# A change to a kernel

A Trainium2 kernel in raw Bass. Each change is traced through the code before it is run; then its result is given, and at the end why.

## The inputs

From the reference program:

~~~python
kernel_name = 'mk_xattn_ffn_d4_seqx_r8_e48c22'
~~~

The reference program's inputs, by name, type and shape:

~~~text
x: float32 [128, 64, 128]
ctx_1024: float32 [128, 64, 128]
mask_Bx1xSxS2_ff0: float32 [128, 1, 64, 64]
mask_SxS2_bk1: bool [64, 64]
L0_xattn_w_q: float32 [128, 128]
L0_xattn_w_k: float32 [128, 128]
L0_xattn_w_v: float32 [128, 128]
L0_xattn_w_o: float32 [128, 128]
L0_ffn_W: float32 [128, 128]
L0_ffn_Wp: float32 [32, 128]
L0_ffn_bp: float32 [32]
L0_ffn_sim: float32 [32, 4]
L0_ffn_temp: float32 [1]
L0_ffn_Wd0: float32 [1, 128]
L0_ffn_Wu0: float32 [128, 1]
L0_ffn_Wd1: float32 [2, 128]
L0_ffn_Wu1: float32 [128, 2]
L0_ffn_Wd2: float32 [4, 128]
L0_ffn_Wu2: float32 [128, 4]
L0_ffn_Wd3: float32 [8, 128]
L0_ffn_Wu3: float32 [128, 8]
L1_xattn_Wq: float32 [128, 128]
L1_xattn_Wk: float32 [128, 128]
L1_xattn_Wv: float32 [128, 128]
L1_xattn_bv: float32 [128]
L1_xattn_Wo: float32 [128, 128]
L1_xattn_bo: float32 [128]
L1_ffn_gate_w: float32 [16, 128]
L1_ffn_w1: float32 [16, 128, 64]
L1_ffn_w3: float32 [16, 128, 64]
L1_ffn_w2: float32 [16, 64, 128]
L2_xattn_wo_w: float32 [128, 128]
L2_xattn_wo_b: float32 [128]
L2_ffn_W_r: float32 [128, 128]
L2_ffn_W_k: float32 [128, 128]
L2_ffn_W_v: float32 [128, 128]
L2_ffn_mu_r: float32 [128]
L2_ffn_mu_k: float32 [128]
L3_xattn_Wq: float32 [128, 128]
L3_xattn_bq: float32 [128]
L3_xattn_Wk: float32 [128, 128]
L3_xattn_bk: float32 [128]
L3_xattn_Wv: float32 [128, 128]
L3_xattn_bv: float32 [128]
L3_xattn_Wo: float32 [128, 128]
L3_xattn_bo: float32 [128]
L3_ffn_wqkv: float32 [2, 128, 1536]
L3_ffn_q_scale: float32 [2, 64]
L3_ffn_k_scale: float32 [2, 64]
L3_ffn_wo: float32 [2, 512, 128]
L3_ffn_ln_g: float32 [2, 128]
L3_ffn_ln_b: float32 [2, 128]
L3_ffn_w1: float32 [2, 128, 682]
L3_ffn_b1: float32 [2, 682]
L3_ffn_w2: float32 [2, 341, 128]
L3_ffn_b2: float32 [2, 128]
~~~

## The kernel

This version passes the check below. Parts that the changes do not touch are left out, as marked.

~~~python
from contextlib import ExitStack
import numpy as np
import concourse.bass as bass
from concourse import mybir
F32 = mybir.dt.float32
ACT = mybir.ActivationFunctionType
ALU = mybir.AluOpType
AX = mybir.AxisListType.X
P = 128
S = 64
NSEQ = 128
TILES = NSEQ * S // P
GT = 4
GROUPS = TILES // GT
GTOK = GT * P
GSEQ = GTOK // S
HEADS = 16
HD = P // HEADS
PAIRS = HEADS // 2
RG = 2
RH = HEADS // RG
RP = P // RG
VC = HD + 1
# ... lines 24 to 31 left out
LHEADS, LD, LPAIRS = 8, 64, 4
INNER = LHEADS * LD
HALF = LD // 2
DEPTH = 2
HID = 341
HC = [(c * P, min(P, HID - c * P)) for c in range((HID + P - 1) // P)]
GROUP_SIGNALS = """
gated_v biased fetched qk_copied p_scaled bias_added a_in_psum added blended bn_done c_loaded chain damped exp_ready expo_ready g_in_psum gated
gates_in_psum gates_ready gates_t_ready gelu_done hidden_in_psum k_in_psum k_placed
kt_ready l_newton l_root l_squared ln_ready logit_ready lv_in_psum m_loaded max_ready
mixed newton norm_ready norms o_ready ot_in_psum ot_ready picked products pt_ready pt_low
q_in_psum qk_in_psum qk_turned qt_ready r0_ready rec_ready relu_done r_in_psum root_steps rotated
route_in_psum router_copied scored shift_loaded shifted sig silu_done squared summed carried
sums_ready times_up top_ready turned unit v_copied v_done v_even v_in_psum v_odd var_ready
weighted x_norm_ready xt_in_psum xt_ready y_done y_ready""".split()
NEG = -(2.0 ** 100)
class Signal:
    def __init__(self, sem):
        self.sem, self.base, self.per, self.ahead = sem, 0, 0, 0
    def opens(self, per, ahead=0):
        self.per, self.ahead = per, ahead
    def closes(self, groups):
        self.base += self.per * groups + self.ahead
        self.per = self.ahead = 0
    def at(self, g, k):
        return g * self.per + (self.base + k)
def build_program(nc, w, x_in, ctx_t, mask_l2, mask_l3, out):
    with ExitStack() as ctx:
        def sb(name, shape, dt=F32):
            return ctx.enter_context(nc.sbuf_tensor(name, shape, dt))
        signals = {}
        def signal(name, per=0, ahead=0):
            if name not in signals:
                assert per == 0 or name in GROUP_SIGNALS, name
                signals[name] = Signal(ctx.enter_context(nc.semaphore(name)))
            signals[name].opens(per, ahead)
            return signals[name]
        def close_stage(groups=GROUPS):
# ... lines 70 to 77 left out
        attn_w = {n: sb("w_" + n, [P, P]) for n in (
            "L0_q", "L0_k", "L0_v", "L0_o", "L1_q", "L1_k", "L1_v", "L1_o", "L2_o",
            "L3_q", "L3_k", "L3_v", "L3_o")}
        row_bias = {n: sb("b_" + n, [P, P]) for n in ("L1_o", "L2_o", "L3_o")}
        col_bias = {n: sb("b_" + n, [P, 1]) for n in ("L1_v", "L3_v", "L3_q", "L3_k")}
# ... lines 83 to 87 left out
        kblk = [sb(f"kblk{i}", [P, RH, GTOK]) for i in range(2)]
# ... lines 89 to 93 left out
        x_norm_t = sb("x_norm_t", [P, GTOK])
# ... lines 95 to 110 left out
        wide = [t[:, :, :].rearrange("p a b -> p (a b)")[:, i * GTOK:(i + 1) * GTOK]
# ... lines 112 to 153 left out
        ps_o = ctx.enter_context(nc.psum_tensor("ps_o", [P, 512], F32))
        ps_pj = ctx.enter_context(nc.psum_tensor("ps_pj", [P, 512], F32))
        carried = signal("carried", GT)
        loaded = signal("loaded")
        loaded_late = signal("loaded_late")
        zeroed = signal("zeroed")
        marked = signal("marked")
        drawn = signal("drawn")
        blanked = [signal("blanked0"), signal("blanked1")]
        picks_32 = probs[0][:, :, :].rearrange("p h k -> p (h k)")
# ... lines 164 to 170 stand in the diff
        late_loads += [(w_low[n][:, :], w["low_" + n]) for n in ("W", "Wp", "sim", "bp", "temp")]
        late_loads += [(w_route[:, 0:PROJ], w["low_WpT"]), (w_route[:, PROJ + NLR:ROUTE], w["low_Wd"]),
                       (w_up[0:RSUM, :], w["low_Wu"]), (w_gate[:, :], w["moe_gate"]), (w_1[:, :, :], w["moe_1"]),
                       (w_3[:, :, :], w["moe_3"]), (w_2[:, :, :], w["moe_2"])]
        late_loads += [(w_mix[n][:, :], w["mix_" + n]) for n in "rkv"]
        late_loads += [(mu[n][:, :], w["mu_" + n]) for n in "rk"]
        late_loads += [(rot_base[:, :, :], w["rot"]), (rot_scale[:, :, :, :], w["rot_scale"])]
        for l in range(DEPTH):
            late_loads += [(w_qkv[l][:, :], w["wqkv"][l]), (w_lo[l][:, :, :], w["lo"][l]),
# ... lines 180 to 182 left out
        def zero_keys_and_values(eng, i):
            blank = blanked[i]
            eng.memset(v2[i][:, :, :, :, :], 0.0).then_inc(blank.sem, 1)
            for j in range(2):
                eng.wait_ge(blank.sem, 1 + j)
# ... lines 188 to 204 stand in the diff
                    dve.memset(row_bias[n][:, :], 0.0).then_inc(zeroed.sem, 1)
                dve.memset(ones[:, :], 1.0).then_inc(zeroed.sem, 1)
                dve.memset(minus_half[:, :], -0.5).then_inc(marked.sem, 1)
                dve.memset(w_up[:, :], 0.0).then_inc(zeroed.sem, 1)
                dve.memset(gates[:, :, :], 0.0).then_inc(zeroed.sem, 1)
                zero_keys_and_values(dve, 0)
                for part_, s in zip(x_chunks, x_loaded):
                    dve.wait_ge(s.sem, 16)
                    for t in range(part_.start, part_.stop):
                        dve.bn_stats(stats_all[:, t, :], x[:, t, :]).then_inc(carried.sem, 1)
                dve.wait_ge(loaded.sem, 16 * len(loads))
                dve.tensor_scalar(masks["L3"][:, :], mask_l3_in[:, :], -NEG, NEG, ALU.mult, ALU.add)\
                   .then_inc(marked.sem, 1)
                dve.wait_ge(drawn.sem, 14)
                for to, of in ((ident_16, ident), (masks["L1"], mask_l1_sb), (masks["causal"], causal)):
                    dve.tensor_copy(to[:, :], of[:, :]).then_inc(marked.sem, 1)
                dve.tensor_copy(pick_expert[:, :, :].rearrange("p c i -> p (c i)"), picks_32).then_inc(marked.sem, 1)
            @block.gpsimd
            def _(pool):
                zero_keys_and_values(pool, 1)
                pool.wait_ge(blanked[1].sem, 4)
# ... lines 226 to 229 left out
                pool.affine_select(out=ident[:, :], in_=ident[:, :], compare_op=ALU.not_equal, fill=1.0,
                                   base=0, pattern=[[-1, P]], channel_multiplier=1).then_inc(drawn.sem, 1)
                pool.wait_ge(drawn.sem, 2)
                pool.memset(mask_l1_sb[:, :], 0.0).then_inc(drawn.sem, 1)
                for b in range(2):
                    rows = mask_l1_sb[b * S:(b + 1) * S, :]
                    pool.wait_ge(drawn.sem, 3 + 2 * b)
                    pool.affine_select(out=rows, in_=rows, compare_op=ALU.is_gt, fill=NEG,
                                       base=0, pattern=[[-1, S]], channel_multiplier=1)\
# ... lines 239 to 243 left out
                for b in range(2):
                    rows = causal[b * S:(b + 1) * S, :]
                    pool.wait_ge(drawn.sem, 8 + b)
                    pool.affine_select(out=rows, in_=rows, compare_op=ALU.is_ge, fill=NEG,
                                       base=0, pattern=[[-1, S]], channel_multiplier=1)\
# ... lines 249 to 253 left out
                for k in range(3):
                    pool.affine_select(out=picks, in_=picks, compare_op=ALU.not_equal, fill=1.0, base=-EXPERTS * k,
                                       pattern=[[-2, EC], [-1, 2], [0, INTER]], channel_multiplier=1)\
# ... lines 257 to 262 stand in the diff
        pe_turn = signal("pe_turn")
        bn_done = signal("bn_done")
        var_ready = signal("var_ready")
# ... lines 266 to 269 left out
        xt_in_psum = signal("xt_in_psum")
        xt_ready = signal("xt_ready")
        added = signal("added")
        chain_all = signal("chain_all")
        roots_all = signal("roots_all")
        def open_front(added_per, norm=True, root_on_pool=False, carry=False):
            for s, per in ((xt_in_psum, 1), (xt_ready, 1), (added, added_per)):
# ... lines 277 to 289 left out
        def tile_stats(dve, g, u, shifted=None):
            rows = tile_of(g, u) if shifted is None else shifted[:, u, :]
            dve.bn_stats(bn[:, u, :], rows).then_inc(bn_done.sem, 1)
# ... lines 293 to 296 left out
        def variance(dve, g):
            dve.wait_ge(bn_done.sem, bn_done.at(g, GT))
            dve.tensor_tensor(mean[:, :], bn[:, :, 1], bn[:, :, 4], ALU.add).then_inc(bn_done.sem, 1)
            dve.tensor_tensor(mean_gap[:, :], bn[:, :, 1], bn[:, :, 4], ALU.subtract)\
               .then_inc(bn_done.sem, 1)
            dve.tensor_tensor(dev[:, :], bn[:, :, 2], bn[:, :, 5], ALU.add).then_inc(bn_done.sem, 1)
            dve.wait_ge(bn_done.sem, bn_done.at(g, GT + 3))
            dve.tensor_scalar(mean[:, :], mean[:, :], 0.5, None, ALU.mult).then_inc(bn_done.sem, 1)
# ... lines 305 to 371 left out
        def root_act(act, g):
# ... lines 373 to 376 left out
            act.activation(r0[:, :], var_log[:, :], ACT.Exp, scale=-0.5).then_inc(r0_ready.sem, 1)
# ... lines 378 to 401 left out
        def has(g):
            return not isinstance(g, int) or 0 <= g < GROUPS
        def wait_past(eng, s, g, k):
# ... lines 405 to 411 stand in the diff
            masked = mask_per_seq is not None
            open_front(GT, norm=False, carry=True)
            c_loaded = signal("c_loaded", 16)
            m_loaded = signal("m_loaded", 64 if masked else 0)
            k_placed = signal("k_placed", 16 * HEADS)
            k_in_psum = signal("k_in_psum", 1 if project else 0)
            kt_ready = signal("kt_ready", 1 if project else 0)
# ... lines 419 to 421 left out
            q_in_psum = signal("q_in_psum", 1 if project else 0)
            qt_ready = signal("qt_ready", 1 if project else 0)
# ... lines 424 to 426 left out
            exp_ready = signal("exp_ready", GT)
# ... lines 428 to 435 left out
            bias_added = signal("bias_added", 1 if bv is not None else 0)
            bias_made = signal("bias_made_" + name)
            q_signal = qt_ready if project else xt_ready
# ... lines 439 to 444 stand in the diff
                @block.sync
                def _(sp):
                    def load(g, par):
                        wait_past(sp, v_in_psum, g - 1, 0)
                        sp.sem_inc(sp_turn.sem, 1)
                        wait_past(sp, c_loaded, g, 0)
                        sp.sem_inc(sp_turn.sem, 1)
                        src = ctx_t[:, bass.ds(g * GTOK, GTOK)].rearrange("p (b k) -> p b k", k=S)
                        sp.dma_start(ci[par][:, :, 0, :], src).then_inc(c_loaded.sem, 16)
                        if masked:
                            wait_past(sp, scored, g - 1, 0)
                            sp.sem_inc(sp_turn.sem, 1)
                            wait_past(sp, m_loaded, g, 0)
                            sp.sem_inc(sp_turn.sem, 1)
                            for c in range(RG):
                                for b in range(2):
                                    sp.dma_start(mask2[par][c * S:(c + 1) * S, :, b, :],
                                                 mask_per_seq[b * S:(b + 1) * S, bass.ds(g * GT, GT), :])\
                                      .then_inc(m_loaded.sem, 16)
                    def place_keys(g, par):
                        if project:
                            sp.wait_ge(kt_ready.sem, kt_ready.at(g, 1))
                            sp.sem_inc(sp_turn.sem, 1)
                        else:
                            sp.wait_ge(c_loaded.sem, c_loaded.at(g, 16))
                            sp.sem_inc(sp_turn.sem, 1)
                            wait_past(sp, k_placed, g, 0)
                            sp.sem_inc(sp_turn.sem, 1)
                        wait_past(sp, scored, g - 1, 0)
                        sp.sem_inc(sp_turn.sem, 1)
                        src = k_t[:, :] if project else ci[par][:, :, 0, :]
                        for h in range(HEADS):
                            rows = slice(h * HD, (h + 1) * HD)
                            dst = kblk[par][rows, h % RH, :]
                            if not project:
                                dst = dst.rearrange("p (b k) -> p b k", k=S)
                            sp.dma_start(dst, src[rows]).then_inc(k_placed.sem, 16)
                    def body(g, par):
                        if has(g + 2):
                            if not project:
# ... lines 485 to 494 stand in the diff
                        pool.wait_ge(x_norm_ready.sem, x_norm_ready.at(g, GT))
                        pool.sem_inc(pool_turn.sem, 1)
                        rows = x[:, bass.ds(g * GT, GT), :]
                        pool.tensor_tensor(rows, rows, out_bias[name][:, :].unsqueeze(1).broadcast_to([P, GT, P]),
                                           ALU.add).then_inc(bias_added.sem, 1)
                    pool.wait_ge(bias_made.sem, 3)
                    run_pipeline(pool, body, 0)
                @block.vector
                def _(dve):
                    def values_even(g, par):
                        dve.wait_ge(v_in_psum.sem, v_in_psum.at(g, 1))
                        wait_past(dve, summed, g - 1, 0)
                        src = ps_pj[0:S, :].rearrange("p (b r d) -> p b r d", b=GSEQ, d=HD)
                        dve.tensor_copy(v2[par][0:S, :, :, 0, 0:HD], src).then_inc(v_even.sem, 1)
# ... lines 509 to 517 left out
                    def divide(g, u):
# ... lines 519 to 522 left out
                        dve.reciprocal(inverse, accumulated[:, :, HD]).then_inc(rec_ready.sem, 1)
# ... lines 524 to 527 left out
                    def add_residual(g, u):
                        if u == 0 and bv is not None:
                            dve.wait_ge(bias_added.sem, bias_added.at(g, 1))
# ... lines 531 to 533 left out
                        if relu:
                            dve.scalar_tensor_tensor(out=rows, in0=projected, scalar=0.0, in1=rows, op0=ALU.max,
                                                     op1=ALU.add).then_inc(added.sem, 1)
# ... lines 537 to 587 left out
                    if bv is not None:
                        dve.tensor_copy(o[:, :, :].rearrange("p h d -> p (h d)"), bv[:, 0:1].broadcast_to([P, P]))\
                           .then_inc(bias_made.sem, 1)
                    run_pipeline(dve, body, 2)
                @block.scalar
# ... lines 593 to 599 stand in the diff
                        if bk is None:
                            act.activation(k_t[:, :], ps_pj[:, :], ACT.Copy).then_inc(kt_ready.sem, 1)
                        else:
                            act.activation(k_t[:, :], ps_pj[:, :], ACT.Identity, bias=bk[:, 0:1])\
                               .then_inc(kt_ready.sem, 1)
                    def values_odd(g, par):
                        act.wait_ge(v_in_psum.sem, v_in_psum.at(g, 1))
                        wait_past(act, summed, g - 1, 0)
                        src = ps_pj[S:P, :].rearrange("p (b r d) -> p b r d", b=GSEQ, d=HD)
                        act.activation(v2[par][S:P, :, :, 1, 0:HD], src, ACT.Copy).then_inc(v_odd.sem, 1)
                    def x_transposed(g, par):
                        act.wait_ge(xt_in_psum.sem, xt_in_psum.at(g, 1))
                        if project:
                            wait_past(act, q_in_psum, g, 0)
                            act.activation(x_norm_t[:, :], ps_pj[:, :], ACT.Copy).then_inc(xt_ready.sem, 1)
                        else:
                            wait_past(act, scored, g - 1, 0)
                            act.activation(q_t[par][:, :], ps_pj[:, :], ACT.Copy).then_inc(xt_ready.sem, 1)
                    def queries(g, par):
# ... lines 619 to 622 left out
                        if bq is None:
                            act.activation(q_t[par][:, :], ps_pj[:, :], ACT.Copy).then_inc(qt_ready.sem, 1)
# ... lines 625 to 627 left out
                    def exponentials(g, u):
                        act.wait_ge(shifted.sem, shifted.at(g, u + 1))
                        p = probs[u % 2][:, :, :]
                        act.activation(p, p, ACT.Exp, scale=scale).then_inc(exp_ready.sem, 1)
                    def copy_turned(g, u):
                        act.wait_ge(turned.sem, turned.at(g, u + 1))
                        wait_past(act, summed, g, u)
                        act.activation(probs_t[:, :, :], ps_pt[:, :, :].rearrange("p a (r t) -> p (a r) t", t=P),
                                       ACT.Copy).then_inc(pt_ready.sem, 1)
                    def o_transposed(g, u):
                        act.wait_ge(ot_in_psum.sem, ot_in_psum.at(g, u + 1))
                        wait_past(act, y_ready, g, u)
                        act.activation(o_t[:, :], ps_pt[:, 0, 0:P], ACT.Copy).then_inc(ot_ready.sem, 1)
# ... lines 641 to 671 left out
                    if bv is not None:
                        act.wait_ge(bias_made.sem, 2)
                        act.activation(out_bias[name][:, :], projected, ACT.Copy).then_inc(bias_made.sem, 1)
                    run_pipeline(act, body, 2)
# ... lines 676 to 681 stand in the diff
                            pe.wait_ge(c_loaded.sem, c_loaded.at(g, 16))
                            pe.matmul(ps_pj[:, :], wk[:, :], ci[par][:, :, 0, :], start=True, stop=True)\
                              .then_inc(k_in_psum.sem, 1)
                    def turn_x(g):
                        if project:
                            pe.wait_ge(kt_ready.sem, kt_ready.at(g, 1))
                        transpose_x(pe, g)
                    def project_q(g):
                        if not project:
                            return
                        pe.wait_ge(xt_ready.sem, xt_ready.at(g, 1))
                        pe.matmul(ps_pj[:, :], wq[:, :], x_norm_t[:, :], start=True, stop=True)\
                          .then_inc(q_in_psum.sem, 1)
                    def project_v(g, par):
                        pe.wait_ge(c_loaded.sem, c_loaded.at(g, 16))
# ... lines 697 to 702 left out
                    def scores(g, u, par):
                        if u == 0:
                            pe.wait_ge(q_signal.sem, q_signal.at(g, 1))
                            pe.wait_ge(k_placed.sem, k_placed.at(g, 16 * HEADS))
# ... lines 707 to 710 left out
                        bank = ps_scores[u % 2]
                        plain = mask is None and not masked
                        for c in range(0 if plain else RG):
                            rows = slice(c * RP, (c + 1) * RP)
                            for b in range(2):
                                dst = bank[b * S:(b + 1) * S, c, :]
# ... lines 717 to 825 left out
        class Steps:
            def __init__(self, eng, sig, g, k=0):
                self.eng, self.sig, self.g, self.k = eng, sig, g, k
# ... lines 829 to 837 left out
        def prepare_low_rank():
# ... lines 839 to 843 left out
            with nc.Block() as block:
                @block.vector
                def _(dve):
                    step = Steps(dve, prep, 0)
                    step(dve.tensor_tensor(sq[0:PROJ, :], sim[:, :], sim[:, :], ALU.mult))
                    step(dve.tensor_scalar(temp[:, :], temp[:, :], float(np.log(100.0)), None, ALU.min))
                    step(dve.memset(wide[0][:, 0:P], 0.0))
                    step(dve.tensor_scalar(wide[0][0:PROJ, 0:P], ones[0:PROJ, :], w_low["bp"][:, 0:1], None, ALU.mult))
                    dve.wait_ge(prep_pe.sem, 1)
                    step(dve.tensor_scalar(nrm, ps_pj[:, 0:NLR], 1e-24, float(2 ** LOG_SCALE), ALU.max, ALU.mult))
                    dve.wait_ge(prep_act.sem, 3)
                    step(dve.tensor_tensor(work, root_, root_, ALU.mult))
                    step(dve.tensor_tensor(work, work, nrm, ALU.mult))
                    step(dve.tensor_scalar(work, work, -0.5, 1.5, ALU.mult, ALU.add))
                    step(dve.tensor_tensor(root_, root_, work, ALU.mult))
                    step(dve.tensor_scalar(root_, root_, float(2 ** LOG_SCALE), None, ALU.mult))
                    step(dve.tensor_scalar(root_, root_, temp[:, 0:1], None, ALU.mult))
                    step(dve.tensor_tensor(sim[:, :], sim[:, :], root_[0:PROJ, :], ALU.mult))
                    dve.wait_ge(prep_pe.sem, 3)
                    step(dve.tensor_copy(w_route[:, PROJ:PROJ + NLR], ps_pj[:, 0:NLR]))
                    step(dve.tensor_copy(b_route[:, 0:PROJ + NLR], ps_o[:, 0:PROJ + NLR]))
                    step(dve.memset(b_route[:, PROJ + NLR:ROUTE], 0.0))
                @block.scalar
                def _(act):
                    act.preload_act_table_set(LN_EXP)
                    act.wait_ge(prep.sem, prep.at(0, 2))
                    act.activation(temp[:, :], temp[:, :], ACT.Exp).then_inc(prep_act.sem, 1)
                    act.wait_ge(prep.sem, prep.at(0, 5))
                    act.activation(work, nrm, ACT.Ln).then_inc(prep_act.sem, 1)
                    act.wait_ge(prep_act.sem, 2)
                    act.activation(root_, work, ACT.Exp, scale=-0.5).then_inc(prep_act.sem, 1)
                @block.tensor
                def _(pe):
                    pe.wait_ge(prep.sem, prep.at(0, 4))
                    pe.matmul(ps_pj[:, 0:NLR], ones[0:PROJ, :], sq[0:PROJ, :], start=True, stop=True)\
                      .then_inc(prep_pe.sem, 1)
                    pe.wait_ge(prep.sem, prep.at(0, 12))
                    pe.matmul(ps_pj[:, 0:NLR], w_low["Wp"][:, :], sim[:, :], start=True, stop=True)\
                      .then_inc(prep_pe.sem, 1)
                    pe.matmul(ps_o[:, 0:PROJ], wide[0][0:PROJ, 0:P], ident[0:PROJ, 0:PROJ], start=True, stop=True)
                    pe.matmul(ps_o[:, PROJ:PROJ + NLR], wide[0][0:PROJ, 0:P], sim[:, :], start=True, stop=True)\
                      .then_inc(prep_pe.sem, 1)
        def low_rank_experts():
            open_front(1, norm=False, carry=True)
            route_in_psum = signal("route_in_psum", 1)
            chain = signal("chain", 25)
            norm_ready = signal("norm_ready", 1)
            root_steps = signal("root_steps", 2)
            logit_ready = signal("logit_ready", 1)
            expo_ready = signal("expo_ready", 1)
            gates_ready = signal("gates_ready", NLR)
# ... lines 895 to 901 stand in the diff
                        if not first:
                            pe.wait_ge(xt_ready.sem, xt_ready.at(g - 1, 1))
                        transpose_x(pe, g)
                        pe.wait_ge(xt_ready.sem, xt_ready.at(g, 1))
                        if not first:
                            pe.wait_ge(chain.sem, chain.at(g - 1, 1))
# ... lines 908 to 912 left out
                    def base(g, par):
                        pe.wait_ge(added.sem, added.at(g, 0))
# ... lines 915 to 917 left out
                    def up(g):
# ... lines 919 to 924 left out
                        for u in range(GT):
                            last = pe.matmul(ps_o[:, u * P:(u + 1) * P], gates_t[:, u * P:(u + 1) * P],
                                             w_up[:, :], start=False, stop=True, skip_group_check=True)
                        last.then_inc(y_done.sem, 1)
                    def body(g, par, ahead, ahead2):
                        base(g, par)
# ... lines 931 to 936 stand in the diff
                @block.scalar
                def _(act):
                    act.preload_act_table_set(LN_EXP)
                    def route_exps(g):
# ... lines 941 to 943 left out
                        act.activation(tiny["c"][:, :], tiny["b"][:, :], ACT.Exp, scale=-0.5)\
                           .then_inc(root_steps.sem, 1)
                        act.wait_ge(logit_ready.sem, logit_ready.at(g, 1))
                        act.activation(small["b"][:, :, 0:NLR], small["a"][:, :, 0:NLR], ACT.Exp)\
                           .then_inc(expo_ready.sem, 1)
                    def body(g, par, ahead, ahead2):
                        act.wait_ge(gates_in_psum.sem, gates_in_psum.at(g, 1))
                        act.wait_ge(y_done.sem, y_done.at(g, 0))
                        act.activation(gates_t[:, :], ps_pt[:, 1, :], ACT.Copy).then_inc(gates_t_ready.sem, 1)
                        if ahead:
                            route_exps(g + 1)
# ... lines 955 to 960 stand in the diff
                    run_groups_2(act, body)
                @block.vector
                def _(dve):
                    def col(t, i):
                        return small[t][:, :, i]
                    def choose(g, more):
                        step = Steps(dve, chain, g)
# ... lines 968 to 972 left out
                        sq = wide[1][:, 0:GT * PROJ].rearrange("p (u c) -> p u c", u=GT)
# ... lines 974 to 1000 left out
                        dve.wait_ge(expo_ready.sem, expo_ready.at(g, 1))
# ... lines 1002 to 1014 left out
                        while step.k < 25:
                            step.k += 1
                            dve.sem_inc(chain.sem, 1)
                    def body(g, par, ahead, ahead2):
# ... lines 1019 to 1022 left out
                        dve.tensor_tensor(flat, ps_o[:, :], flat, ALU.add).then_inc(added.sem, 1)
# ... lines 1024 to 1030 left out
        def mixture():
            open_front(1, norm=False, carry=True)
            CH = 20
# ... lines 1034 to 1036 left out
            chain = signal("chain", CH)
# ... lines 1038 to 1040 left out
            expo_ready = signal("expo_ready", 1)
# ... lines 1042 to 1047 left out
            weighted = signal("weighted", EC, 2)
            mixed = signal("mixed", EC, SLOTS)
            bank_g = [ps_scores[i][:, 0, :] for i in range(2)]
# ... lines 1051 to 1057 stand in the diff
                    def router(g, par):
                        pe.wait_ge(xt_ready.sem, xt_ready.at(g, 1))
                        for u in range(GT):
                            last = pe.matmul(ps_pj[:, u * EXPERTS:(u + 1) * EXPERTS],
                                             q_t[par][:, u * P:(u + 1) * P], w_gate[:, :], start=True, stop=True)
                        last.then_inc(router_in_psum.sem, 1)
                    def transpose_gates(g):
                        pe.wait_ge(gates_ready.sem, gates_ready.at(g, 3))
                        for u in range(GT):
                            last = pe.transpose(ps_pj[:, u * P:(u + 1) * P], gates[:, u, :], ident[:, :])
# ... lines 1068 to 1081 left out
                    def mix(g, c):
                        pe.wait_ge(weighted.sem, weighted.at(g, c + 3))
                        if c == 0:
                            pe.wait_ge(added.sem, added.at(g, 0))
# ... lines 1086 to 1111 left out
                def _(act):
# ... lines 1113 to 1143 left out
                def _(dve):
# ... lines 1145 to 1163 left out
                    def choose(g):
                        step = Steps(dve, chain, g, 3)
                        src, at = "e", 1
                        for dst in ("f", "g", "f", "g"):
# ... lines 1168 to 1170 left out
                            src, at = dst, 2 * at
# ... lines 1172 to 1205 left out
                    def body(g, par, ahead, ahead2):
# ... lines 1207 to 1221 left out
                        dve.tensor_tensor(flat, ps_o[:, :], flat, ALU.add).then_inc(added.sem, 1)
# ... lines 1223 to 1231 left out
                        combine(0, c)
                    run_groups_2(dve, body)
            close_stage()
        def channel_mix():
            open_front(1, norm=False, carry=True)
            k_in_psum = signal("k_in_psum", 1)
            r_in_psum = signal("r_in_psum", 1)
            relu_done = signal("relu_done", 1)
            squared = signal("squared", 1)
            v_done = signal("v_done", 1)
            sig = signal("sig", 1)
            gated_v = signal("gated_v", 1)
# ... lines 1244 to 1246 left out
            bank_v = ps_o[:, :]
            k_act, gate = wide[0:2], wide[2:4]
            w_now = {"k": wide[4][:, 0:P], "r": wide[4][:, P:2 * P]}
# ... lines 1250 to 1256 stand in the diff
                        pe.wait_ge(xt_ready.sem, xt_ready.at(g, 1))
                        wait_past(pe, relu_done, g - 1, 0)
# ... lines 1259 to 1261 left out
                        pe.matmul(out_k, w_past["k"], past, start=False, stop=True).then_inc(k_in_psum.sem, 1)
                    def gates_in(g, par):
# ... lines 1264 to 1266 left out
                        for b in range(GSEQ):
                            dst = bank_r[par][(b % 2) * S:(b % 2 + 1) * S, b // 2 * P:(b // 2 + 1) * P]
                            pe.matmul(dst, padded[par][:, b, 1:S + 1], w_now["r"], start=True, stop=False)
                            last = pe.matmul(dst, padded[par][:, b, 0:S], w_past["r"], start=False, stop=True)
                        last.then_inc(r_in_psum.sem, 1)
                    def values(g, par):
                        pe.wait_ge(squared.sem, squared.at(g, 1))
                        wait_past(pe, gated_v, g, 0)
# ... lines 1275 to 1281 left out
                    def body(g, par):
                        if has(g):
                            values(g, par)
                        if has(g + 2):
                            turn(g + 2)
                        if has(g + 1):
# ... lines 1288 to 1298 stand in the diff
                        wait_past(act, r_in_psum, g - 1, 0)
                        act.activation(padded[par][:, :, 1:S + 1],
                                       ps_pj[:, :].rearrange("p (b t) -> p b t", t=S), ACT.Copy)\
                           .then_inc(xt_ready.sem, 1)
                    def clamp(g, par):
                        act.wait_ge(k_in_psum.sem, k_in_psum.at(g, 1))
                        wait_past(act, v_done, g - 1, 0)
                        act.activation(k_act[par], bank_k[par], ACT.Relu).then_inc(relu_done.sem, 1)
                    def gates_of(g, par):
                        act.wait_ge(r_in_psum.sem, r_in_psum.at(g, 1))
                        wait_past(act, added, g - 1, 0)
# ... lines 1310 to 1320 left out
                def _(pool):
                    def square(g, par):
                        pool.wait_ge(relu_done.sem, relu_done.at(g, 1))
                        pool.sem_inc(pool_turn.sem, 1)
                        pool.tensor_tensor(k_act[par], k_act[par], k_act[par], ALU.mult).then_inc(squared.sem, 1)
                    run_pipeline(pool, square, 0)
                @block.vector
                def _(dve):
                    def body(g, par):
                        if has(g + 2):
                            norm_window(dve, g + 2)
                        if has(g):
                            dve.wait_ge(v_done.sem, v_done.at(g, 1))
                            dve.wait_ge(sig.sem, sig.at(g, 1))
                            dve.tensor_tensor(gate[par], gate[par], bank_v, ALU.mult).then_inc(gated_v.sem, 1)
                            dve.wait_ge(gated_v.sem, gated_v.at(g, 1))
                            flat = window_of(g)
                            dve.tensor_tensor(flat, gate[par], flat, ALU.add).then_inc(added.sem, 1)
# ... lines 1339 to 1355 left out
        def move_shifted(sp, last=False):
            half = P // 2
            def load(g, par):
                rows = bass.ds(g * GT, GT)
                sp.dma_start(hi[par][:, :, 0:half], x[:, rows, 0:half]).then_inc(shift_loaded.sem, 16)
                for b in range(2):
                    sp.dma_start(hi[par][b * S + 1:(b + 1) * S, :, half:P],
                                 x[b * S:(b + 1) * S - 1, rows, half:P]).then_inc(shift_loaded.sem, 16)
# ... lines 1364 to 1384 left out
        biased = signal("biased")
        fetched = signal("fetched")
        first_rows = signal("first_rows")
        tables = signal("tables")
        def prepare_layers():
            with nc.Block() as block:
                @block.gpsimd
                def _(pool):
                    for i in range(2):
                        for b in range(2):
                            pool.memset(hi[i][b * S:b * S + 1, :, P // 2:P], 0.0).then_inc(first_rows.sem, 1)
                @block.vector
                def _(dve):
                    for l in range(DEPTH):
                        for a in range(2):
                            sc = rot_scale[:, l, a, :]
                            dve.tensor_tensor(rot[l][:, 2 * a, :], rot_base[:, 2 * a, :], sc, ALU.mult)\
                               .then_inc(tables.sem, 1)
                            for lo, hi_ in ((0, HALF), (HALF, 0)):
                                dve.tensor_tensor(rot[l][:, 2 * a + 1, lo:lo + HALF],
                                                  rot_base[:, 2 * a + 1, lo:lo + HALF],
                                                  sc[:, hi_:hi_ + HALF], ALU.mult).then_inc(tables.sem, 1)
        parked = [t[:, :].rearrange("p (u c) -> p u c", u=GT) for t in (k_t, x_norm_t)]
        def normalise_residual():
# ... lines 1409 to 1415 left out
            with nc.Block() as block:
                @block.sync
                def _(sp):
                    sp.dma_start(out, x[:, :, :]).then_inc(in_out.sem, 16)
                    sp.wait_ge(in_out.sem, 16)
                @block.scalar
                def _(act):
                    act.preload_act_table_set(LN_EXP)
                    act.wait_ge(all_chain.sem, 7)
                    act.activation(log_, dev_, ACT.Ln).then_inc(all_root.sem, 1)
                    act.wait_ge(all_root.sem, 1)
                    act.activation(root_, log_, ACT.Exp, scale=-0.5).then_inc(all_root.sem, 1)
                @block.gpsimd
                def _(pool):
                    tiles = x[:, back, :]
                    shape = [P, back.stop - back.start, P]
                    pool.wait_ge(in_out.sem, 16)
                    pool.wait_ge(all_chain.sem, 4)
                    pool.tensor_tensor(tiles, tiles, mean_[:, back].unsqueeze(2).broadcast_to(shape), ALU.subtract)\
                        .then_inc(centred.sem, 1)
                    pool.wait_ge(centred.sem, 1)
                    pool.wait_ge(all_chain.sem, 11)
                    pool.tensor_tensor(tiles, tiles, root_[:, back].unsqueeze(2).broadcast_to(shape), ALU.mult)\
                        .then_inc(centred.sem, 1)
                @block.vector
                def _(dve):
# ... lines 1442 to 1465 left out
        def local_attention(l):
# ... lines 1467 to 1478 left out
            qk_copied = signal("qk_copied", GT)
# ... lines 1480 to 1483 left out
            exp_ready = signal("exp_ready", GT)
            sums_ready = signal("sums_ready", GT)
            rec_ready = signal("rec_ready", GT)
            p_scaled = signal("p_scaled", GT)
# ... lines 1488 to 1505 left out
            with nc.Block() as block:
                @block.sync
                def _(sp):
                    move_shifted(sp)
                @block.tensor
                def _(pe):
# ... lines 1512 to 1615 left out
                def _(act):
# ... lines 1617 to 1673 left out
                def _(pool):
# ... lines 1675 to 1705 left out
                def _(dve):
# ... lines 1707 to 1773 left out
        def gated_mlp(l):
            NC = len(HC)
# ... lines 1776 to 1780 left out
            g_in_psum = signal("g_in_psum", NC)
            a_in_psum = signal("a_in_psum", NC)
            gelu_done = signal("gelu_done", NC)
            gated = signal("gated", NC)
# ... lines 1785 to 1787 left out
            with nc.Block() as block:
                @block.sync
                def _(sp):
                    move_shifted(sp, last)
                @block.tensor
                def _(pe):
# ... lines 1794 to 1814 left out
                def _(act):
                    act.preload_act_table_set("gelu_and_others")
                    def copy_normed(g, par, wait_use):
                        act.wait_ge(xt_in_psum.sem, xt_in_psum.at(g, 1))
                        if wait_use:
                            act.wait_ge(a_in_psum.sem, a_in_psum.at(g - 1, 0))
                        act.activation(q_t[par][:, :], ps_pj[:, :], ACT.Identity, scale=ln_gb[l][:, 0:1],
                                       bias=ln_gb[l][:, 1:2]).then_inc(xt_ready.sem, 1)
                    def body(g, par, ahead):
                        for c, (at, m) in enumerate(HC):
                            act.wait_ge(g_in_psum.sem, g_in_psum.at(g, c + 1))
                            act.wait_ge(y_done.sem, y_done.at(g, 0))
                            act.activation(wide[3 + c][0:m, :], bank_g[c % 2][0:m, :], ACT.Gelu,
                                           bias=b_up1[l][0:m, NC + c:NC + c + 1]).then_inc(gelu_done.sem, 1)
                        if ahead:
                            copy_normed(g + 1, 1 - par, True)
                    copy_normed(0, 0, False)
                    run_groups(act, body)
                @block.gpsimd
                def _(pool):
# ... lines 1835 to 1863 left out
                def _(dve):
                    def gate(g, c):
                        m = HC[c][1]
                        dve.wait_ge(a_in_psum.sem, a_in_psum.at(g, c + 1))
                        dve.wait_ge(gelu_done.sem, gelu_done.at(g, c + 1))
                        dve.wait_ge(y_done.sem, y_done.at(g, 0))
                        dve.scalar_tensor_tensor(out=wide[c][0:m, :], in0=bank_a[c % 2][0:m, :],
                                                 scalar=b_up1[l][0:m, c:c + 1], in1=wide[3 + c][0:m, :],
                                                 op0=ALU.add, op1=ALU.mult).then_inc(gated.sem, 1)
                    def body(g, par):
# ... lines 1874 to 1887 left out
                        if now:
                            dve.wait_ge(y_done.sem, y_done.at(g, 1))
                            dve.wait_ge(biased.sem, biased.at(g, biased.per))
                            flat = window_of(g)
                            dve.tensor_tensor(flat, ps_o[:, :], flat, ALU.add).then_inc(added.sem, 1)
# ... lines 1893 to 1898 left out
        flat_parts = kblk[1][:, :, :].rearrange("p h t -> p (h t)")
        rotated_qk, crossed_qk = ([flat_parts[:, (2 * m + i) * 2 * INNER:(2 * m + i + 1) * 2 * INNER] for i in range(2)]
                                  for m in range(2))
        mu_ready = signal("mu_ready")
        def wait_for_late_loads():
            with nc.Block() as block:
# ... lines 1905 to 1911 stand in the diff
        cross_attention("L1", 1.0 / np.sqrt(HD), mask=masks["L1"])
        mixture()
        cross_attention("L2", 1.0, mask_per_seq=mask_l2, project=False, relu=True)
        channel_mix()
        cross_attention("L3", 1.0 / np.sqrt(HD), mask=masks["L3"])
# ... lines 1917 to 1921 left out
def rotary_tables():
    half = np.arange(0, LD, 2, dtype=np.float32)
    t = np.arange(S, dtype=np.float32)
    freqs = t[:, None] * (np.float32(1) / np.float32(10000) ** (half / np.float32(LD)))[None, :]
    freqs = np.concatenate([freqs, freqs], axis=1)
    base = (half + np.float32(0.4 * LD)) / np.float32(1.4 * LD)
    scale = base[None, :] ** ((t - S // 2) / np.float32(S // 2))[:, None]
    scale = np.concatenate([scale, scale], axis=1)
# ... lines 1930 to 1993 left out
~~~

## The check

Each version is built for the chip and then run in the instruction-level simulator with its race detector on. The run must end, and the outputs must be finite and agree with the reference within bounds. A version can fail by a data race, a semaphore race, a deadlock, NaN or inf, wrong values, a read of memory that it has not written, or a refusal by the build. The simulator fills memory that was never written with NaN and refuses most reads of bytes that still belong to an earlier tile.

## Change 1, to the kernel above

~~~diff
--- before.py
+++ after.py
@@ -164,7 +164,7 @@
         x_chunks = [slice(i * TILES // 4, (i + 1) * TILES // 4) for i in range(4)]
         x_loaded = [signal(f"x_loaded{i}") for i in range(4)]
         loads = [(mask_l3_in[0:S, :], mask_l3), (mask_l3_in[S:P, :], mask_l3)]
-        loads += [(attn_w[n][:, :], w[n]) for n in attn_w if n.startswith("L0")]
+        loads += [(attn_w[n][:, :], w[n]) for n in attn_w if n.startswith("L0") and n != "L0_k"]
         late_loads = [(attn_w[n][:, :], w[n]) for n in attn_w if not n.startswith("L0")]
         late_loads += [(row_bias[n][0:1, :], w["b" + n]) for n in row_bias]
         late_loads += [(col_bias[n][:, :], w["b" + n]) for n in col_bias]
@@ -188,17 +188,72 @@
                 eng.memset(v2[i][j * S:(j + 1) * S, :, :, j, HD:VC], 1.0).then_inc(blank.sem, 1)
             eng.wait_ge(blank.sem, 3)
             eng.memset(kblk[i][:, :, :], 0.0).then_inc(blank.sem, 1)
+        class KeysAhead:
+            def __init__(self, name, groups=2, project=True):
+                self.name, self.groups, self.projects = name, groups, project
+                self.room = [wide[5], x_norm_t[:, :]][0:groups]
+                self.bank = [ps_pj[:, :], ps_o[:, :]][0:groups]
+                self.read = signal("ctx_ahead_" + name)
+                self.in_psum, self.copied = signal("k_in_psum"), signal("kt_ready")
+                self.placed = signal("k_placed")
+            def load(self, sp):
+                for i, room in enumerate(self.room):
+                    sp.dma_start(room, ctx_t[:, i * GTOK:(i + 1) * GTOK]).then_inc(self.read.sem, 16)
+            def project(self, pe):
+                if not self.projects:
+                    return
+                pe.wait_ge(self.read.sem, 16 * self.groups)
+                for room, bank in zip(self.room, self.bank):
+                    pe.matmul(bank, attn_w[self.name + "_k"][:, :], room, start=True, stop=True)\
+                      .then_inc(self.in_psum.sem, 1)
+            def copy(self, act):
+                if not self.projects:
+                    return
+                bias = col_bias.get(self.name + "_k")
+                for i, (room, bank) in enumerate(zip(self.room, self.bank)):
+                    act.wait_ge(self.in_psum.sem, self.in_psum.base + i + 1)
+                    if bias is None:
+                        act.activation(room, bank, ACT.Copy).then_inc(self.copied.sem, 1)
+                    else:
+                        act.activation(room, bank, ACT.Identity, bias=bias[:, 0:1]).then_inc(self.copied.sem, 1)
+            def banks_free(self, pe):
+                if self.projects:
+                    pe.wait_ge(self.copied.sem, self.copied.base + self.groups)
+            def place(self, sp):
+                if not self.projects:
+                    sp.wait_ge(self.read.sem, 16 * self.groups)
+                for i, room in enumerate(self.room):
+                    if self.projects:
+                        sp.wait_ge(self.copied.sem, self.copied.base + i + 1)
+                    if i:
+                        sp.wait_ge(self.placed.sem, self.placed.base + 16 * HEADS)
+                    for h in range(HEADS):
+                        rows = slice(h * HD, (h + 1) * HD)
+                        sp.dma_start(kblk[i][rows, h % RH, :], room[rows]).then_inc(self.placed.sem, 16)
+            def run(self, sp):
+                self.load(sp)
+                self.place(sp)
+        key_weight = signal("key_weight")
+        keys_ahead = KeysAhead("L0", 1)
         with nc.Block() as block:
             @block.sync
             def _(sp):
+                sp.dma_start(attn_w["L0_k"][:, :], w["L0_k"]).then_inc(key_weight.sem, 16)
+                keys_ahead.load(sp)
                 for part_, s in zip(x_chunks, x_loaded):
                     sp.dma_start(x[:, part_, :], x_in[:, part_, :]).then_inc(s.sem, 16)
                 for dst, src in loads:
                     sp.dma_start(dst, src).then_inc(loaded.sem, 16)
-                sp.wait_ge(zeroed.sem, len(row_bias) + 3)
-                for dst, src in late_loads:
-                    sp.dma_start(dst, src).then_inc(loaded_late.sem, 16)
+                sp.wait_ge(blanked[0].sem, 4)
+                keys_ahead.place(sp)
                 sp.wait_ge(loaded.sem, 16 * len(loads))
+            @block.tensor
+            def _(pe):
+                pe.wait_ge(key_weight.sem, 16)
+                keys_ahead.project(pe)
+            @block.scalar
+            def _(act):
+                keys_ahead.copy(act)
             @block.vector
             def _(dve):
                 for n in row_bias:
@@ -257,6 +312,7 @@
                         .then_inc(drawn.sem, 1)
                     pool.wait_ge(drawn.sem, 12 + k)
         carried.closes(GROUPS)
+        loaded.base = 16 * len(loads)
         sp_turn = signal("sp_turn")
         pool_turn = signal("pool_turn")
         dve_turn = signal("dve_turn")
@@ -405,7 +461,7 @@
             value = s.at(g, k)
             if not isinstance(value, int) or value > s.base:
                 eng.wait_ge(s.sem, value)
-        def cross_attention(name, scale, mask=None, mask_per_seq=None, project=True, relu=False):
+        def cross_attention(name, scale, mask=None, mask_per_seq=None, project=True, relu=False, ahead=2):
             wq, wk, wv, wo = (attn_w.get(f"{name}_{n}", ident) for n in "qkvo")
             bv, bo = col_bias.get(name + "_v"), row_bias.get(name + "_o")
             bq, bk = col_bias.get(name + "_q"), col_bias.get(name + "_k")
@@ -439,6 +495,8 @@
             accumulated = ps_o[:, 0:HEADS * VC].rearrange("p (h c) -> p h c", c=VC)
             projected = ps_o[:, 384:384 + P]
             value_weights = wv[:, :].rearrange("p (r j d) -> p r j d", j=2, d=HD)
+            def in_advance(g):
+                return isinstance(g, int) and g < ahead
             def scores_of(u):
                 return ps_scores[u % 2].rearrange("p c (h k) -> p (c h) k", k=S)
             with nc.Block() as block:
@@ -485,10 +543,14 @@
                                 wait_past(sp, k_placed, g + 1, 0)
                                 sp.sem_inc(sp_turn.sem, 1)
                             load(g + 2, par)
-                            place_keys(g + 2, par)
+                            if not in_advance(g + 2):
+                                place_keys(g + 2, par)
                     run_pipeline(sp, body, 2)
                 @block.gpsimd
                 def _(pool):
+                    if name == "L0":
+                        for dst, src in late_loads:
+                            pool.dma_start(dst, src).then_inc(loaded_late.sem, 16)
                     if bv is None:
                         return
                     def body(g, par):
@@ -593,7 +655,7 @@
                 def _(act):
                     act.preload_act_table_set(LN_EXP)
                     def keys(g):
-                        if not project:
+                        if not project or in_advance(g):
                             return
                         act.wait_ge(k_in_psum.sem, k_in_psum.at(g, 1))
                         wait_past(act, k_placed, g, 0)
@@ -676,6 +738,8 @@
                 @block.tensor
                 def _(pe):
                     def project_k(g, par):
+                        if in_advance(g):
+                            return
                         wait_past(pe, v_even, g, 0)
                         wait_past(pe, v_odd, g, 0)
                         if project:
@@ -895,7 +959,11 @@
             gates_in_psum = signal("gates_in_psum", 1)
             gates_t_ready = signal("gates_t_ready", 1)
             y_done = signal("y_done", 1)
+            keys_ahead = KeysAhead("L1")
             with nc.Block() as block:
+                @block.sync
+                def _(sp):
+                    keys_ahead.run(sp)
                 @block.tensor
                 def _(pe):
                     def turn_and_route(g, par, first=False):
@@ -931,6 +999,8 @@
                         up(g)
                         if ahead2:
                             turn_and_route(g + 2, par)
+                    keys_ahead.project(pe)
+                    keys_ahead.banks_free(pe)
                     turn_and_route(0, 0, True)
                     turn_and_route(1, 1)
                     run_groups_2(pe, body)
@@ -955,6 +1025,7 @@
                         if ahead2:
                             copy_x_transposed(act, g + 2, par, y_done, y_done.at(g, 1))
                     all_roots(act)
+                    keys_ahead.copy(act)
                     copy_x_transposed(act, 0, 0, None, 0)
                     copy_x_transposed(act, 1, 1, None, 0)
                     route_exps(0)
@@ -1051,7 +1122,11 @@
             bank_u = [ps_scores[i][:, 1, :] for i in range(2)]
             bank_s = [ps_pt[:, i, :] for i in range(2)]
             hid = wide[0:SLOTS]
+            keys_ahead = KeysAhead("L2", project=False)
             with nc.Block() as block:
+                @block.sync
+                def _(sp):
+                    keys_ahead.run(sp)
                 @block.tensor
                 def _(pe):
                     pe.sem_inc(mixed.sem, SLOTS)
@@ -1250,7 +1325,11 @@
             w_past = {"k": wide[4][:, 2 * P:3 * P], "r": wide[4][:, 3 * P:4 * P]}
             padded = [t[:, :, :, :].rearrange("p b j k -> p (b j k)")[:, 0:GSEQ * (S + 1)]
                       .rearrange("p (b t) -> p b t", t=S + 1) for t in ci]
+            keys_ahead = KeysAhead("L3")
             with nc.Block() as block:
+                @block.sync
+                def _(sp):
+                    keys_ahead.run(sp)
                 @block.tensor
                 def _(pe):
                     def keys(g, par):
@@ -1288,11 +1367,14 @@
                             gates_in(g + 1, 1 - par)
                         if has(g + 2):
                             keys(g + 2, par)
+                    keys_ahead.project(pe)
+                    keys_ahead.banks_free(pe)
                     pe.wait_ge(mix_ready.sem, 8)
                     run_pipeline(pe, body, 2)
                 @block.scalar
                 def _(act):
                     all_roots(act)
+                    keys_ahead.copy(act)
                     act.preload_act_table_set("sigmoid_and_others")
                     def place(g, par):
                         act.wait_ge(xt_in_psum.sem, xt_in_psum.at(g, 1))
@@ -1905,7 +1987,7 @@
                 @block.sync
                 def _(sp):
                     sp.wait_ge(loaded_late.sem, 16 * len(late_loads))
-        cross_attention("L0", 1.0 / np.sqrt(HD))
+        cross_attention("L0", 1.0 / np.sqrt(HD), ahead=1)
         wait_for_late_loads()
         prepare_low_rank()
         low_rank_experts()
~~~

### Trace

1. The hunks, in order.
- Setup: `L0_k` leaves `loads` and has its own signal `key_weight`. The attention weights outside L0 stay in `late_loads`.
- First block: the new class `KeysAhead` uses rooms `wide[5]` and `x_norm_t`, banks `ps_pj` and `ps_o`, semaphores `ctx_ahead_*`, `k_in_psum`, `kt_ready` and `k_placed`, and destination `kblk[i]`. SP drops the `zeroed` wait and the late loads. PE and ACT bodies are added.
- `loaded.base = 16 * len(loads)` is added.
- `cross_attention` gets `ahead=2` and `in_advance(g)`. SP `place_keys`, ACT `keys` and PE `project_k` skip those groups. In L0, Pool issues the late loads.
- `low_rank_experts` builds `KeysAhead("L1")`, with SP, PE and ACT work.
- `mixture` builds `KeysAhead("L2", project=False)`, with SP work only.
- `channel_mix` builds `KeysAhead("L3")`, with SP, PE and ACT work.
- The L0 call passes `ahead=1`.

2. First block, L0 with one group. SP loads `L0_k` (`key_weight` reaches 16) and context columns 0 to 511 into `wide[5]` (`ctx_ahead_L0` reaches 16). PE waits for both at 16, then `pe.matmul(bank, attn_w["L0_k"]...)` writes 512 fp32 columns of `ps_pj`, exactly one bank. ACT waits for `k_in_psum` at its base + 1 and copies into `wide[5]`; the matmul's read of that room is complete by then. SP waits for `kt_ready` at its base + 1 and issues 16 DMAs. Is `kblk[0]` zeroed before that? `zero_keys_and_values` makes increments 1, 2, 3 and then the `kblk` memset's 4, and SP has `sp.wait_ge(blanked[0].sem, 4)`. That closes it. Whether `wide[5]` overlaps `probs[0]`, where Pool draws `picks_32`, depends on lines left out.

3. Late loads on Pool. Did the removed `zeroed` wait protect anything? It kept the `row_bias` and `w_up` memsets ahead of DMAs into rows of those tensors. The DMAs now issue inside the L0 block, after the first `nc.Block()` has ended, while the memsets belong to that block's DVE body. The passing kernel relies on the same block boundary for the L0 weights, whose only wait is SP's on `loaded`. Plain copies from GpSimd are legal. The consumers wait in `wait_for_late_loads` for `16 * len(late_loads)`, and the list still has the same entries apart from none removed, since `L0_k` was never in it. No fault follows from the printed lines.

4. L0 attention, `ahead=1`. `k_placed` has per 256. The advance work placed group 0 without moving `base`, since its signals were opened with per 0, so `k_placed.at(0, 256)` is `base` + 256 and is met by the 16 advance DMAs. For group 1, `kt_ready.at(1, 1)` is `base` + 2: the advance copy gave 1 and `keys(1)` gives the second. `keys(0)`, `project_k(0)` and `place_keys(0)` are all skipped, so no increment is made twice. A middle group, 8, expects `kt_ready` at `base` + 9, which is one advance copy plus groups 1 to 8. The last, 15, expects `base` + 16. `turn_x(0)` needs `kt_ready` at `base` + 1, already there. The counts agree.

5. L1, prepared in `low_rank_experts`. At that point `k_in_psum`, `kt_ready` and `k_placed` should sit at bases 16, 16 and 4096, assuming the unprinted `close_stage` closes every group signal. The printed part of this stage uses none of the three itself. PE fills `ps_pj` and `ps_o`, then `banks_free` waits for `kt_ready` at base + 2 before `turn_and_route(0, 0, True)` reuses `ps_pj`. ACT copies both before `copy_x_transposed(act, 0, ...)`. SP sends group 0's 16 DMAs, waits for `placed.base + 256`, then sends group 1's. L1 then opens per 1 and 256 from the same bases, and groups 0 and 1 are already counted. Consistent.

6. L2, prepared in `mixture`. `project=False`, so only loads and placements happen, and `k_placed` rises by 512. L2's groups 0 and 1 skip `place_keys`. Does `hid = wide[0:SLOTS]` reach `wide[5]`? The value of `SLOTS` is left out, so this stays open, without weight.

7. L3, prepared in `channel_mix`. Does this stage use any of the three signals itself? It does: `k_in_psum = signal("k_in_psum", 1)`, incremented by `pe.matmul(out_k, w_past["k"], past, ...).then_inc(k_in_psum.sem, 1)` and awaited by `act.wait_ge(k_in_psum.sem, k_in_psum.at(g, 1))` in `clamp`. Later in the same function `KeysAhead("L3")` runs `signal("k_in_psum")`. The name exists, so the same object is returned after `signals[name].opens(per, ahead)` with per 0. The stage's per of 1 is overwritten before the block is built.

8. The effect, with B for the base. `at(g, 1)` is `g * 0 + B + 1`, so it is B + 1 for every g. PE's program starts with `keys_ahead.project(pe)`, whose two matmuls raise the semaphore to B + 1 and B + 2. ACT's `keys_ahead.copy(act)` waits for precisely those values. When ACT reaches `clamp(0)`, its wait for B + 1 is already met, although PE's `keys(0)` may not have written `bank_k[0]`. The first real key increment is B + 3. For g = 8 the wait is still B + 1, and for g = 15 likewise.

9. Does another wait order the Relu after the key matmul? `clamp` otherwise has only `wait_past(act, v_done, g - 1, 0)`. That demands `v_done` for groups through g - 2, and nothing of `keys(g)`. ACT's own `place` supplies `xt_ready`, which PE awaits before `keys`; that is an edge from ACT to PE, the wrong direction. PE's `relu_done` wait protects an older read, not this one. So the ACT read of `bank_k[par]` and the PE write of it have no ordering. The Trainium skill's PSUM page says a TensorE write and a ScalarE read of the same bank and quadrant at one time raise a collision, and that the engines need a semaphore between them.

10. Consequences behind that. `Signal.closes` adds `per * groups`, so `k_in_psum.base` would not advance by 16 for this stage, and L3's `keys(g)` waits would pass early too. Wrong values would follow, but later. The `k_in_psum` increments all come from PE in program order, so the premature wait itself is met by a definite increment. A semaphore race is the weaker label. No wait lacks an increment in these lines, so no hang is indicated.

11. Weighing. Steps 2 to 5 balance. The fault in steps 7 to 9 is present on every schedule: reopening `k_in_psum` with per 0 removes the only edge from the channel-mix key matmul to the Relu that reads its bank. The forecast is that the race detector will report an unordered PSUM access in `channel_mix`, ahead of any comparison of values.

Verdict before the run: it fails with a data race (chance of passing: 4 in 100).

### Result

The version failed with a data race.

~~~text
RaceCondition: Single-core race (core 0)
WRITE(x_norm_t) without proper synchronization with prior op READ(x_norm_t) that updates k_placed to 4369, but this WRITE only waited on k_placed >= 4353. The prior op is SDMA packets on HWDGE queue of SP (qSPDynamicHW) engines 0,1,2,3,4,5,6,7 (#301 on engine 0).
Prior Instruction I-2929 :  SP DMACopy wait:S[k_placed]>=4353 out=[dt.float32@kblk1_set:[[4096, 8], [1, 512]]] in=[dt.float32@x_norm_t_set:[[512, 8], [1, 512]]] queue=qSPDynamicHW mode=Copy oob_is_err=True cce_op=AluOpType.bypass single_packet=False ant_dge_precooked=False  update:S[k_placed]+=16
Current Instruction I-4807 : ACT Activation wait:S[xt_in_psum]>=34 out=[dt.float32@x_norm_t_set:[[512, 128], [1, 512]]] in=[dt.float32@ps_pj_set:[[512, 128], [1, 512]], 0, 1, 0] func=ActivationFunctionType.Copy  update:S[xt_ready]++1
~~~

## Trying a fix

The prior instruction, an SP copy on `k_placed`, is the first of group 1's eight-row reads of `x_norm_t` into `kblk[1]`, issued by `KeysAhead("L1").place`. It waits for 4353, group 0's full count, and raises it to 4369. The current ACT write is `x_transposed` in L1. `place` ends without awaiting group 1's 256 increments, and the new `in_advance` return in `keys` skips `wait_past(act, k_placed, g, 0)`. Nothing therefore orders those reads before the write. The repair has to await the last group's placement before the block ends; `place` serves every stage. Separately, step 7's fault stands: `signal("k_in_psum")` zeroes channel_mix's per. That stage needs another signal; `q_in_psum` is also PE to ACT, one per group, and needs no new semaphore.

~~~diff
--- before.py
+++ after.py
@@ -231,4 +231,5 @@
                         rows = slice(h * HD, (h + 1) * HD)
                         sp.dma_start(kblk[i][rows, h % RH, :], room[rows]).then_inc(self.placed.sem, 16)
+                sp.wait_ge(self.placed.sem, self.placed.base + 16 * HEADS * self.groups)
             def run(self, sp):
                 self.load(sp)
@@ -1310,5 +1311,5 @@
         def channel_mix():
             open_front(1, norm=False, carry=True)
-            k_in_psum = signal("k_in_psum", 1)
+            k_in_psum = signal("q_in_psum", 1)
             r_in_psum = signal("r_in_psum", 1)
             relu_done = signal("relu_done", 1)
~~~

The new wait covers all 16 or 32 placement DMAs, which SP has already issued, so it cannot hang, and the block's end carries the completion to ACT. In `channel_mix`, `clamp` again waits for a per-group count, while the two advance increments stay with L3's `k_in_psum`. The risks are left-out lines: likely `close_stage` closes `q_in_psum` as it does the others, and `hid = wide[0:SLOTS]` may overlap `wide[5]` in `mixture`. These leave moderate doubt. Chance of passing: 73 in 100.

The patched version passed the check.

The pass confirms that both hunks together satisfy the check; it was not run on a chip. The wait at the end of `place` cures the race. The try's "has to await the last group's placement before the block ends" is stricter than the race asks: in L1, a wait by ACT for that count before its first write of `x_norm_t` would order the two as well. For L0 the wait adds more order than the printed lines call for, since `scores(0)` waits for that count; which stage writes `wide[5]` next is in left-out lines. It also gives up overlap of the last placements with the block's end. The try's skipped `wait_past(act, k_placed, g, 0)` asks at g = 1 for group 0's count alone. The `q_in_psum` hunk relied on left-out lines and is not proven alone.

## Why change 1 failed

The Trainium skill's page on DMA gives the rule: only the full semaphore count shows that a transfer has landed, so issuing a read does not free its source. PE asks for group 1's count in `scores(1)`, after the write. Before the change `x_norm_t` was no source of key DMAs, and `wait_past(act, k_placed, g, 0)` guarded `k_t`. On a chip the whole low-rank stage separates the two, so overwriting is improbable but unguarded (not run).

The trace in hindsight. The outcome was reached by a wrong cause: step 11 forecast "an unordered PSUM access in `channel_mix`", but the message reports an SBUF buffer, earlier, in L1.

Step 11's "Steps 2 to 5 balance" holds for counts only. Step 5 reached the spot and did not ask what awaits group 1's DMAs before their source is written again. Its base of "4096" rested on the unprinted `close_stage`; the message's count is one higher, for a reason that the printed lines do not show.

Steps 7 to 10 name a second fault that the printed code supports: `k_in_psum` reopened with per 0. Whether the lost wait leaves the Relu's read unordered, as steps 9 and 11 say outright, turns also on the order of calls in ACT's body, which is left out. No run showed it, and none tested its mend alone. The patched version lacks it, since `channel_mix` there counts on `q_in_psum`. Step 6's doubt about `SLOTS` rested on left-out lines. Step 3 calls SP's wait on `loaded` the only one, but DVE also waits for that count in the first block; nothing turned on it.

To carry over. When DMAs are issued early from a buffer that a later stage overwrites, check that some wait ordered before the overwrite covers the completion of the last batch, not only of the batch before it.
